# A change to a kernel

A Trainium2 kernel in Tile. Each change is traced through the code before it is run; then its result is given, and at the end why.

## The inputs

From the reference program:

~~~python
kernel_name = 'mk_conv_seq_d2_conv_nchw512_f4ee38'
~~~

The reference program's inputs, by name, type and shape:

~~~text
x: float32 [8, 512, 32, 32]
L0_conv_gn_weight: float32 [512]
L0_conv_gn_bias: float32 [512]
L0_conv_w_qkv: float32 [1536, 512]
L0_conv_b_qkv: float32 [1536]
L0_conv_w_proj: float32 [512, 512]
L0_conv_b_proj: float32 [512]
L1_conv_gamma: float32 [512]
L1_conv_beta: float32 [512]
L1_conv_q_w: float32 [512, 512]
L1_conv_q_b: float32 [512]
L1_conv_k_w: float32 [512, 512]
L1_conv_k_b: float32 [512]
L1_conv_v_w: float32 [512, 512]
L1_conv_v_b: float32 [512]
L1_conv_p_w: float32 [512, 512]
L1_conv_p_b: float32 [512]
~~~

## The kernel

This version passes the check below. Parts that the changes do not touch are left out, as marked.

~~~python
from contextlib import ExitStack
import concourse.bass as bass
import concourse.tile as tile
from concourse import mybir
from concourse.bass import ds, ts
from concourse.masks import make_identity
from concourse._compat import with_exitstack
F32 = mybir.dt.float32
I32 = mybir.dt.int32
AF = mybir.ActivationFunctionType
ALU = mybir.AluOpType
AX = mybir.AxisListType
P = 128
EPS = 1e-5
ORDER = (1, 5, 2, 6, 7, 3, 4)
NBIG = 35
RECIPROCALS_MIN, RECIPROCALS_MAX = 1e-20, 1e20
PARAMS = ["gn_w0", "gn_b0", "bq0", "bk0", "bv0", "bp0", "gn_w1", "gn_b1", "bq1", "bk1", "bv1", "bp1"]
@with_exitstack
def two_attention_blocks_kernel(
    ctx: ExitStack,
    tc: tile.TileContext,
# ... lines 23 to 27 left out
):
    nc = tc.nc
    B, C, T = x.shape
    KC = C // P
    HT = T // 2
    NS = T // P
    const = ctx.enter_context(tc.tile_pool(name="const", bufs=1))
    small = ctx.enter_context(tc.tile_pool(name="small", bufs=3))
    par = const.tile([P, 4 * len(PARAMS)], F32, name="par")
    nc.scalar.dma_start(par, params)
    gm = const.tile([P, 2, P], F32, name="gm")
    nc.scalar.dma_start(gm, gmat.rearrange("l p m -> p l m"))
    ones = const.tile([P, 1], F32, name="ones")
    nc.vector.memset(ones, 1.0)
    fold = const.tile([P, 32], F32, name="fold")
    mhalf = const.tile([P, KC], F32, name="mhalf")
    nc.vector.memset(mhalf, -0.5)
    def matmul(*args, **kw):
        tc.keep_in_program_order(nc.tensor.matmul(*args, **kw))
    def transpose(*args):
        tc.keep_in_program_order(nc.tensor.transpose(*args))
    def pcols(name):
        i = 4 * PARAMS.index(name)
        return par[:, i : i + 4]
    def pcol(name, c):
        return pcols(name)[:, c : c + 1]
    ubias = const.tile([P, KC], F32, name="ubias")
    obias = [const.tile([P, KC], F32, name=f"obias{i}") for i in range(2)]
    dram = ctx.enter_context(tc.tile_pool(name="dram", bufs=1, space=bass.MemoryType.DRAM))
    products = {n: dram.tile([C, C], F32, name=f"product_{n}") for n in "mz"}
    weights = {"q": w[0], "k": w[1], "v": w[2], "p": w[3], **products}
    class GroupNorm:
        def __init__(self, layer, uid, pinned=False, halves=False):
            self.layer, self.uid, self.pinned, self.halves = layer, uid, pinned, halves
            self.mv = small.tile([P, KC, 2], F32, tag="mv", name=f"mv_{uid}")
            self.st = [None] * KC
        def half_stats(self, c, half, xh):
            if self.st[c] is None:
                self.st[c] = small.tile([P, 2, 6], F32, tag="bnst", bufs=8, name=f"bnst_{self.uid}_{c}")
            stats = nc.vector.bn_stats(self.st[c][:, half, :], xh)
            if self.pinned:
                tc.keep_in_program_order(stats)
        def end_stats(self, c):
            nc.vector.bn_aggr(self.mv[:, c, :], self.st[c])
        def stats(self, c, xt):
            for i in range(2):
                self.half_stats(c, i, xt[:, ts(i, HT)])
            self.end_stats(c)
        def over_group(self, ps, rhs):
            for cols in (ts(0, 64), ts(1, 64)) if self.halves else (slice(0, P),):
                matmul(ps[cols, :], gm[:, self.layer, cols], rhs, start=True, stop=True)
        def group_mean(self, ps):
            mean, var = self.mv[:, :, 0], self.mv[:, :, 1]
            self.over_group(ps, mean)
            self.gmean = small.tile([P, KC], F32, tag="gmean", name=f"gmean_{self.uid}")
            nc.vector.tensor_copy(self.gmean, ps)
            d = small.tile([P, KC], F32, tag="d", name=f"d_{self.uid}")
            nc.vector.tensor_sub(d, mean, self.gmean)
            d2 = small.tile([P, KC], F32, tag="d2", name=f"d2_{self.uid}")
            nc.vector.tensor_mul(d2, d, d)
            self.dv = small.tile([P, KC], F32, tag="dv", name=f"dv_{self.uid}")
            nc.vector.tensor_add(self.dv, d2, var)
        def affine(self, ps):
            self.over_group(ps, self.dv)
            ve = small.tile([P, KC], F32, tag="ve", name=f"ve_{self.uid}")
            nc.vector.tensor_scalar(ve, ps, EPS, None, ALU.add)
            rstd = small.tile([P, KC], F32, tag="rstd", name=f"rstd_{self.uid}")
            nc.gpsimd.tensor_tensor(rstd, ve, mhalf, ALU.pow)
            self.s = small.tile([P, KC], F32, tag="s", bufs=4, name=f"s_{self.uid}")
            nc.gpsimd.tensor_tensor(self.s, rstd, pcols(f"gn_w{self.layer}"), ALU.mult)
            ms = small.tile([P, KC], F32, tag="ms", name=f"ms_{self.uid}")
            nc.gpsimd.tensor_tensor(ms, self.gmean, self.s, ALU.mult)
            self.b = small.tile([P, KC], F32, tag="b", bufs=4, name=f"b_{self.uid}")
            nc.gpsimd.tensor_tensor(self.b, pcols(f"gn_b{self.layer}"), ms, ALU.subtract)
        def apply(self, engine, dst, src, c):
            s, b = self.s[:, c : c + 1], self.b[:, c : c + 1]
            if engine is nc.scalar:
                tc.keep_in_program_order(nc.scalar.activation(dst, src, AF.Identity, bias=b, scale=s))
            else:
                engine.tensor_scalar(dst, src, s, b, ALU.mult, ALU.add)
    def left_sums(lo, hi, s124, add, sub):
        n = len(lo)
        s1, s2, s4 = ([f(j) for j in range(n)] for f in s124)
        a11, a21, a12, a22 = [l[0] for l in lo], [l[1] for l in lo], [h[0] for h in hi], [h[1] for h in hi]
        steps = [lambda j=j: add(s1[j], a21[j], a22[j]) for j in range(n)]
        steps += [lambda j=j: sub(s2[j], s1[j], a11[j]) for j in range(n)]
        steps += [lambda j=j: sub(a21[j], a11[j], a21[j]) for j in range(n)]
        steps += [lambda j=j: sub(s4[j], a12[j], s2[j]) for j in range(n)]
        return {1: a11, 2: a12, 3: s4, 4: a22, 5: s1, 6: s2, 7: a21}, steps
    def right_sums(lo, hi, t124, sub):
        n = len(lo)
        t1, t2, t4 = ([f(j) for j in range(n)] for f in t124)
        b11, b12, b21, b22 = [l[0] for l in lo], [l[1] for l in lo], [h[0] for h in hi], [h[1] for h in hi]
        steps = [lambda j=j: sub(t1[j], b12[j], b11[j]) for j in range(n)]
        steps += [lambda j=j: sub(t2[j], b22[j], t1[j]) for j in range(n)]
        steps += [lambda j=j: sub(b12[j], b22[j], b12[j]) for j in range(n)]
        steps += [lambda j=j: sub(t4[j], b21[j], t2[j]) for j in range(n)]
        return {1: b11, 2: b21, 3: b22, 4: t4, 5: t1, 6: t2, 7: b12}, steps
    def main_path(ctx):
        big = ctx.enter_context(tc.tile_pool(name="big", bufs=NBIG))
        wpool = ctx.enter_context(tc.tile_pool(name="wpool", bufs=3))
        upool = ctx.enter_context(tc.tile_pool(name="upool", bufs=1))
        rpool = ctx.enter_context(tc.tile_pool(name="rpool", bufs=2))
        stretches = B * (2 * KC + 1)
        all_rows = dram.tile([stretches, 2, 4, P], F32, name="all_rows")
        taken = []
        apool = ctx.enter_context(tc.tile_pool(name="kept", bufs=2, space=bass.MemoryType.DRAM))
        spool = ctx.enter_context(tc.tile_pool(name="spill", bufs=2, space=bass.MemoryType.DRAM))
        ps_acc = ctx.enter_context(tc.tile_pool(name="ps_acc", bufs=2, space=bass.MemoryType.PSUM))
        def big_tile(name, shape=(P, T)):
            return big.tile(list(shape), F32, tag="big", name=name)
        def pair_tile(name):
            return big_tile(name, (P, 2, HT))
        def acc_tile(name):
            return ps_acc.tile([P, HT], F32, tag="acc", name=name)
        ps_pools = []
        ps_stack = ctx.enter_context(ExitStack())
        def psum_pools(stage, bufs):
            finish()
            ps_stack.close()
            ps_pools[:] = [
                ps_stack.enter_context(
                    tc.tile_pool(name=f"ps_{stage}_{n}", bufs=bufs, space=bass.MemoryType.PSUM)
                ) for n in "abc"
            ]
        def load_x(b, c, what):
            t = big_tile(f"{what}_{b}_{c}")
            nc.sync.dma_start(t, x[b, c * P : (c + 1) * P, :])
            return t
        background = []
        def run_background(n):
            for _ in range(min(n, len(background))):
                background.pop(0)()
        def all_background():
            run_background(len(background))
        tail = []
        def finish():
            while tail:
                tail.pop(0)()
        def wino(uid, mm, done, middle=(6, 2, 5, 7), hooks=(), after=(), back=2, early=None):
# ... lines 168 to 170 left out
            def u_tile(what, i):
                return upool.tile([P, HT], F32, tag=f"{what}{i}", bufs=2 if what == "t" else 1, name=f"{what}{i}_{uid}")
            def upper(t, i, what):
                t[i] = u_tile(what, i)
                nc.vector.tensor_add(t[i], ps["b", i], t1[i])
            def step(p):
                n = bank[p]
                for i in range(2):
                    start = (n, i) not in ps
                    if start:
                        ps[n, i] = ps_pools["abc".index(n)].tile([P, HT], F32, tag="ps", name=f"ps{n}{i}_{uid}")
# ... lines 182 to 196 left out
                    elif p == 3:
                        done(i, 0, 1, ps["c", i], u2[i])
                run_background(back)
                for f in hooks.pop(0) if hooks else ():
                    f()
            step(1)
            finish()
            for p in middle:
                step(p)
            tail.extend([lambda: step(4), lambda: step(3), *after])
        pin = tc.keep_in_program_order
        wdram = {n: dram.tile([P, 7, 2, C // 2], F32, name=f"sums_{n}") for n in weights}
        def weight_factors(t):
            return {p: t[:, ORDER.index(p), :, :] for p in range(1, 8)}
        def prepare(n):
            t = wpool.tile([P, 7, 2, C // 2], F32, tag="w", name=f"prepare_{n}")
            half = lambda kh, mh: weights[n][ts(kh, C // 2), ts(mh, C // 2)].rearrange("(k p) m -> p k m", p=P)
            f = weight_factors(t)
            for p, kh, mh in ((1, 0, 0), (7, 0, 1), (4, 1, 1), (2, 1, 0)):
                load = nc.sync.dma_start(f[p], half(kh, mh))
                if n == "v":
                    tc.keep_in_program_order(load)
            _, steps = left_sums(
                [(f[1], f[7])], [(f[2], f[4])], (lambda j: f[5], lambda j: f[6], lambda j: f[3]),
                lambda *a: tc.keep_in_program_order(nc.vector.tensor_add(*a)),
                lambda *a: tc.keep_in_program_order(nc.vector.tensor_sub(*a)),
            )
            return t, steps
        def keep(n, t):
            return nc.sync.dma_start(wdram[n], t)
        wdram2 = {n: dram.tile([P, 7, 7, P], F32, name=f"sums2_{n}") for n in "qkmvpz"}
        def second_sums(n, t, engine, pin=lambda ins: ins, inside=True):
# ... lines 229 to 233 left out
            else:
                u = wpool.tile([P, 4, 7, P], F32, tag="w", name=f"prepare2_{n}")
                s1, s2, s3, s4 = (u[:, i, :, :] for i in range(4))
            f2 = (a11, a12, s4, a22, s1, s2, s3)
            def store():
                for j, f in enumerate(f2):
                    pin(nc.sync.dma_start(wdram2[n][:, :, j, :], f))
# ... lines 241 to 250 left out
        def keep2(n, t):
            for f in second_sums(n, t, nc.gpsimd, inside=False)[1]:
                f()
# ... lines 254 to 262 left out
        def load_weight(pin=lambda ins: ins):
            n = uses.pop(0) if uses else None
            if n is not None:
                t = wpool.tile([P, 7 * C], F32, tag="w", name=f"w_{n[0]}_{len(uses)}")
# ... lines 267 to 275 left out
        def weight_part(n):
            name, t = loaded.pop(0)
            assert name == n
            return t
        def weight(n):
            return weight_factors(weight_part(n))
        def image_factors(h, uid, sub=nc.vector.tensor_sub):
            tiles = [pair_tile(f"t{i}_{uid}") for i in (1, 2, 4)]
            halves = lambda t: (t[:, :HT], t[:, HT:])
            return right_sums(
                [halves(t) for t in h[:2]], [halves(t) for t in h[2:]],
                [lambda j, t=t: t[:, j, :] for t in tiles], sub,
            )
        def by_channel(wf, hf, uid, done, **kw):
            def mm(p, i, ps, start):
                for k in range(2):
                    matmul(ps, wf[p][:, k, ts(i, P)], hf[p][k], start=start and k == 0, stop=k == 1, skip_group_check=True)
            wino(uid, mm, done, **kw)
        def z_factors():
            t, steps = prepare("z")
            sums = second_sums("z", t, nc.vector, pin, False)[1]
            load = lambda: load_weight(pin)
            return {5: steps, 6: sums[:2], 8: sums[2:4], 12: [sums[4], load, load]}
        def biased(out, bias):
            def done(i, r, c, ps, u):
                oc = 2 * r + i
                dst = out[oc][:, ts(c, HT)]
                if u is None:
                    nc.scalar.activation(dst, ps, AF.Identity, bias=bias[:, oc : oc + 1])
                else:
                    nc.vector.scalar_tensor_tensor(dst, ps, bias[:, oc : oc + 1], u, ALU.add, ALU.add)
            return done
        def channel_tiles(name):
            return [big_tile(f"{name}_{c}") for c in range(KC)]
        def conv(wf, hf, bias, name, **kw):
            out = channel_tiles(name)
            by_channel(wf, hf, name, biased(out, bias), **kw)
            return out
        def inner_factors(hf, uid, pin=lambda ins: ins, engine=nc.gpsimd):
            f, steps = {}, []
            for p in ORDER:
                t = big_tile(f"inner{p}_{uid}", (P, 4, 2 * P))
                t1, t2, t3, t4 = (t[:, i, :] for i in range(4))
                b11, b12, b21, b22 = (hf[p][k][:, ts(i, 2 * P)] for k in range(2) for i in range(2))
                f[p] = {1: b11, 2: b21, 3: b22, 4: t4, 5: t1, 6: t2, 7: t3}
                def make(engine=engine, ops=((t1, b12, b11), (t2, b22, t1), (t3, b22, b12), (t4, b21, t2))):
                    for dst, x, y in ops:
                        pin(engine.tensor_tensor(dst, x, y, ALU.subtract))
                steps.append(make)
            return f, steps
        def query_factors(f, uid):
            t = big_tile(f"inner_{uid}", (P, 4, 2 * P))
            s1, s2, s3, s4 = (t[:, i, :] for i in range(4))
            a11, a21, a12, a22 = (f[k][:, ts(i, 2 * P)] for k in range(2) for i in range(2))
            for dst, x, y, op in (
                (s1, a21, a22, ALU.add), (s2, s1, a11, ALU.subtract), (s3, a11, a21, ALU.subtract),
                (s4, a12, s2, ALU.subtract),
            ):
                tc.keep_in_program_order(nc.gpsimd.tensor_tensor(dst, x, y, op))
            return {1: a11, 2: a12, 3: s4, 4: a22, 5: s1, 6: s2, 7: s3}
        def inner_steps(uid, parity, k, mm, add, y, x, extra, after7, final, early=(), defer=None, flush=None, between=(), order=None):
            ps, tmp = {}, {}
            def bank(n):
                ps[n] = ps_pools["abc".index(n)].tile([P, 2, 2 * P], F32, tag="ps", name=f"ps{n}_{uid}")[:, :k, :]
            def keep_tmp(what, tag):
                tmp[what] = upool.tile([P, 2, 2 * P], F32, tag=f"{tag}{parity}", name=f"{what}_{uid}")[:, :k, :]
                return tmp[what]
            def put(dst, n, at):
                if x is None:
                    (d,) = dst
                    nc.scalar.copy(d, ps[n])
                else:
                    add(dst, ps[n], x(*at))
# ... lines 349 to 386 left out
            def run():
                if order is None:
                    step(1)
                    finish()
                    steps = [6, 5, *between, 2, 7] if between else [6, 2, 5, 7]
                else:
                    three, four, *rest = tail
                    tail.clear()
                    steps = [{-3: three, -4: four}.get(j, j) for j in order] + rest
                for g in early:
                    g()
                for j in steps:
                    j() if callable(j) else step(j)
                for g in after7:
# ... lines 401 to 404 left out
        def conv2(n, f, bias, name, hooks=(), after=(), by_tokens=False, alone=False, own=None):
            out = channel_tiles(name)
            hooks = list(hooks)
            def blocks(places, r, cc):
                if len(places) == 2 and places[0][0] == places[1][0] and places[0][1] < places[1][1]:
                    t = out[2 * places[0][0] + r].rearrange("p (c q n) -> p c q n", c=2, q=2)
                    return [t[:, :, cc, :]]
                return [
                    out[2 * i + r].rearrange("p (c q n) -> p c q n", c=2, q=2)[:, c : c + 1, cc, :] for i, c in places
                ]
            def add(dst, ps, x, parts=None):
                n = max(len(dst), len(x))
                pin = (lambda ins: ins) if parts is None or 0 in parts else tc.keep_in_program_order
                for i in range(n) if parts is None else parts:
                    d = dst[i] if len(dst) == n else dst[0][:, i : i + 1, :]
                    psi = ps[:, i : i + 1, :] if n > 1 else ps
                    xi = x[i] if len(x) == n else x[0][:, i : i + 1, :]
                    if isinstance(d, tuple):
                        d, oc = d
                        nc.vector.scalar_tensor_tensor(d, psi, bias[:, oc : oc + 1], xi, ALU.add, ALU.add)
                    else:
                        pin(nc.vector.tensor_add(d, psi, xi))
            def more(dst, x, y, r, cc):
                (d,), (x,), (y,) = (blocks([at], r, cc) for at in (dst, x, y))
                nc.gpsimd.tensor_tensor(d, x, y, ALU.add)
            def biased_half(i, c):
                if bias is not None:
                    for r in range(2):
                        oc = 2 * i + r
                        t = out[oc][:, ts(c, HT)]
                        tc.keep_in_program_order(nc.scalar.activation(t, t, AF.Identity, bias=bias[:, oc : oc + 1]))
            def pair(s, products, y, x, final, **kw):
                def written(r, cc):
                    to = blocks(y, r, cc)
                    if s < 3 or bias is None:
                        return to
                    return [(t, 2 * i + r) for t, (i, _) in zip(to, y)]
                def weight_of(i, j):
                    if own:
                        return own(products[i], j)
                    return weights2[s // 2][:, (0, 2, 0, 1)[s] + i, j - 1, :]
                def mm(ps, j, start):
                    for i, p in enumerate(products):
                        wt = weight_of(i, j)
                        if not by_tokens:
                            matmul(ps[:, i, :], wt, f[p][j], start=start and i == 0, stop=True, skip_group_check=True)
                            continue
                        for h in range(2):
                            matmul(
                                ps[:, i, ts(h, P)], f[p][j][:, ts(h, P)], wt,
                                start=start and (i, h) == (0, 0), stop=True, skip_group_check=True,
                            )
                def extra(r, cc, read, done):
                    if products == (7,):
                        if read:
                            more((0, 1), (0, 1), (1, 1), r, cc)
                        if done:
                            more((1, 1), (1, 0), (1, 1), r, cc)
# ... lines 463 to 473 left out
            if not own:
                weights2.append(weight_part((n, 1)))
            ahead, end = pair(
                3, (3, 4), [(0, 1), (1, 0)], [(0, 1), (1, 0)], [*load, *after],
                order=(-3, 6, 5, -4, 7, 2) if alone else (-3, 6, -4, 2, 5, 7),
            )
            pair(
                2, (7,), [(1, 0)], [(0, 1)], [lambda: biased_half(1, 1)], flush=second, between=[lambda: ahead(1)],
            )[1]()
            end()
            return out
        def fold_keys(total, red, t):
            tc.keep_in_program_order(
                nc.vector.tensor_reduce(
                    red[:, ts(t, 32)], total.rearrange("p j (c b) -> p (j c) b", b=32), AX.X, ALU.add, apply_transpose=True
                )
            )
        def fold_tile(uid):
            return small.tile([P, 64], F32, tag="red", name=f"red_{uid}")
        def reciprocals(red, n, uid, across, queue):
# ... lines 494 to 497 left out
            recs = small.tile([64, 32], F32, tag="recs", name=f"recs_{uid}")[: 32 * n]
# ... lines 499 to 505 left out
            else:
                r = rpool.tile([P, 2, HT], F32, tag="r", bufs=1, name=f"r_{uid}")[:, :n]
# ... lines 508 to 511 left out
        def attention0(b, q, k, v, a, extra, store=None):
            n = 0
            scaled, behind, waiting, folded = [], [], [], 0
            for hp in range(KC):
                for tb in (0, 1) if hp < KC - 1 or store else (1, 0):
# ... lines 517 to 519 left out
                    for s in range(NS):
                        sc = ps_pools[(0, 2, 1)[n % 3]].tile([P, 2, HT], F32, tag="sc", name=f"sc_{uid}_{s}")
# ... lines 522 to 568 left out
                    def scale(hp=hp, dst=dst, red=red, n=folded, uid=uid, direct=direct, engine=engine, scaled=scaled):
                        r = reciprocals(red, n, uid, False, nc.scalar if direct else nc.sync)
                        scaled.append(lambda: tc.keep_in_program_order(engine.tensor_tensor(dst, dst, r, ALU.mult)))
                        if store:
                            scaled.append(lambda: store(hp))
# ... lines 574 to 582 left out
            return scaled, behind
        def scores1(f, gf, gsteps, first, uid, stats):
            scale = C**-0.5
            e = {(c, cc, r): pair_tile(f"e_{uid}_{c}{cc}{r}") for r in range(2) for c in range(2) for cc in range(2)}
            total = pair_tile(f"sum_{uid}")
            g2 = {1: first}
            def factors(p):
                g2[p] = query_factors(gf[p], f"{p}_{uid}")
            def blocks(at, r, cc):
                return [e[at[1], cc, at[0]][:, :, ts(r, 2 * P)]]
            def add(dst, ps, x):
                nc.vector.tensor_add(dst[0], ps, x[0])
            def more(dst, x, y, r, cc):
                tc.keep_in_program_order(
                    nc.gpsimd.tensor_tensor(blocks(dst, r, cc)[0], blocks(x, r, cc)[0], blocks(y, r, cc)[0], ALU.add)
                )
            def exps(r, c):
                for cc in (1, 0):
                    nc.scalar.activation(e[c, cc, r], e[c, cc, r], AF.Exp, scale=scale)
            def add_up(r, c):
                engine = nc.gpsimd if r == c else nc.vector
                on = lambda *a: lambda: tc.keep_in_program_order(engine.tensor_tensor(*a, ALU.add))
                dst, terms = total[:, r, :], [e[c, cc, r][:, i, :] for cc in range(2) for i in range(2)]
                if r == c:
                    return [on(dst, *terms[:2]), *(on(dst, dst, t) for t in terms[2:])]
                return [on(dst, dst, t) for t in terms]
            def product(s, p, y, x, before, small, after7=(), final=()):
                def mm(ps, j, start):
                    for i in range(2):
                        matmul(
                            ps[:, i, :], f[p][j][:, ts(i, P)], g2[p][j], start=start and i == 0, stop=True, skip_group_check=True
                        )
                def extra(r, cc, read, written):
                    if p == 6 and written:
                        more((0, 1), (1, 0), (1, 1), r, cc)
                    if p == 7 and written:
                        more((1, 1), (1, 0), (1, 1), r, cc)
# ... lines 620 to 623 left out
                run()
            product(0, 1, (1, 0), None, [2], stats[:3] + gsteps[:2])
            product(1, 2, (0, 0), (1, 0), [5], gsteps[2:4], (), [lambda: exps(0, 0)])
            product(2, 5, (1, 1), None, [6, 4], gsteps[4:] + stats[3:5])
            product(3, 6, (1, 0), (1, 0), [7, 3], [])
            product(4, 7, (1, 0), (1, 0), [], stats[5:7])
# ... lines 630 to 636 left out
            on = lambda *a: lambda: tc.keep_in_program_order(nc.gpsimd.tensor_tensor(*a))
            steps = [
                on(dst[cc], x[cc], y[cc], op) for dst, x, y, op in (
                    (b12, b22, b12, ALU.subtract), (t2, b12, b11, ALU.add), (t1, b22, t2, ALU.subtract),
# ... lines 641 to 643 left out
            fs = {1: b11, 2: b21, 3: b22, 4: t4, 5: t1, 6: t2, 7: b12}
            return total, {p: [x[:, i, :] for x in fs[p] for i in range(2)] for p in fs}, steps
        def values1(b, zf, ef, state, xt, uid, hooks):
            last = b == B - 1
            def mm(p, i, ps, start):
                cut = 2 if last and (p, i) == (3, 1) else 1
                for part in range(cut):
                    cols = ts(part, HT // cut)
                    for k in range(4):
                        matmul(
                            ps[:, cols], zf[p][i][:, ts(k, P)], ef[p][k][:, cols],
                            start=start and k == 0, stop=k == 3, skip_group_check=True,
                        )
            def added(xh, o, oc, pin=lambda ins: ins):
                pin(nc.vector.scalar_tensor_tensor(xh, o, obias[1][:, oc : oc + 1], xh, ALU.add, ALU.add))
            def early(i, u):
                xh = xt[i][:, ts(1, HT)]
                nc.vector.tensor_mul(u, u, state["r"][:, 1, :])
                added(xh, u, i)
            def done(i, row, c, ps, u):
# ... lines 664 to 680 left out
                nc.sync.dma_start(dst, xh)
            wino(f"av_{uid}", mm, done, middle=(2, 5, 6, 7), hooks=hooks, back=4, early=early if last else None)
        def norm_hooks(norm, uid):
            return [
                [], [all_background], [lambda: norm.group_mean(acc_tile(f"gmean_{uid}")[:, :KC])],
                [lambda: norm.affine(acc_tile(f"gvar_{uid}")[:, :KC])],
            ]
        def by_head(v):
            return lambda s, head: v[head // 2][:, s * P + head % 2 * 64 : s * P + head % 2 * 64 + 64]
        def raw(n, i):
            ts_ = [pair_tile(f"raw{n}_{h}") for h in range(2)]
            for kc in range(KC):
                nc.sync.dma_start(ts_[kc // 2][:, kc % 2, :], w[i, ts(kc, P), :])
            return [ts_[kc // 2][:, kc % 2, :] for kc in range(KC)]
        def ps_tile(n, name):
            return acc_tile(name) if n == "acc" else ps_pools["abc".index(n)].tile([P, HT], F32, tag="ps", name=name)
        def spread(f, n):
            for i in range(n):
                f(i, nc.scalar.copy if i % 2 else nc.vector.tensor_copy)
        ident = []
        def natural(wt, nm, banks, cut=1):
            ts_ = [pair_tile(f"nat{nm}_{h}") for h in range(2)]
            t = [ts_[o // 2][:, o % 2, :] for o in range(KC)]
            pt = [ps_tile(banks[o // 2], f"tr_w{nm}_{o}") for o in range(KC)]
            for kc in range(KC):
                for o in range(KC):
                    transpose(pt[o][:, ts(kc, P)], wt[kc][:, ts(o, P)], ident[0])
            for h in range(cut):
                spread(lambda o, copy: tc.keep_in_program_order(copy(t[o][:, ts(h, C // cut)], pt[o][:, ts(h, C // cut)])), KC)
            return t
        def product(lhs, rhs, nm, hooks=(), banks="aaaa", defer=False):
            hooks = dict(hooks)
            ts_ = [pair_tile(f"prod{nm}_{h}") for h in range(2)]
            def part(ic):
                ps = ps_tile(banks[ic], f"ps_w{nm}_{ic}")
                for kc in range(KC):
                    matmul(ps, lhs[kc][:, ts(ic, P)], rhs[kc], start=(kc == 0), stop=(kc == KC - 1))
                    if ic * KC + kc in hooks:
                        hooks[ic * KC + kc]()
                nc.scalar.copy(ts_[ic // 2][:, ic % 2, :], ps)
                if ic % 2:
                    nc.sync.dma_start(
                        products[nm][ts(ic // 2, C // 2), :].rearrange("(kc p) o -> p kc o", p=P), ts_[ic // 2]
                    )
            for ic in range(KC - defer):
                part(ic)
            if defer:
                tail.append(lambda: part(KC - 1))
        def bias_products(lhs):
            n = len(lhs)
            ps = ps_tile("c", "ps_bias")
            for kc in range(KC):
                for i, (m, vec) in enumerate(lhs):
                    matmul(ps[32 * i : 32 * i + 1, :], pcol(vec, kc), m[kc], start=(kc == 0), stop=(kc == KC - 1))
            row = big_tile("bias_rows")
            rows = dram.tile([n, C], F32, name="bias_rows_dram")
            for i in range(n):
                nc.vector.tensor_copy(row[32 * i : 32 * i + 1, :C], ps[32 * i : 32 * i + 1, :])
            nc.sync.dma_start(rows, row[0 : 32 * n : 32, :C])
            cols = const.tile([P, n, KC], F32, name="bias_cols")
            for i in range(n):
                nc.sync.dma_start(cols[:, i, :], rows[i].rearrange("(c p) -> p c", p=P))
            return [cols[:, i, :] for i in range(n)]
        def prologue():
            ident.append(rpool.tile([P, P], F32, tag="ident", bufs=1, name="ident"))
            make_identity(nc, ident[0])
            nc.vector.tensor_reduce(fold, ident[0].rearrange("p (g b) -> p b g", g=4), AX.X, ALU.add)
            raw_k = raw("k", 5)
            raw_q = raw("q", 4)
            h0 = [load_x(0, c, "h0") for c in range(KC)]
            first = {n: prepare(n) for n in "qk"}
            raw_v, raw_p0, raw_p = raw("v", 6), raw("p0", 3), raw("p", 7)
            first["v"] = prepare("v")
            wk = natural(raw_k, "k", ("a", "b"))
            wq = natural(raw_q, "q", ("c", "acc"), 2)
            norm = GroupNorm(0, "0_0", pinned=True)
            for c in range(KC):
                norm.stats(c, h0[c])
            hf, steps = image_factors(h0, "h0_0")
            def normed():
                norm.affine(acc_tile("gvar_0_0")[:, :KC])
                for c in range(KC):
                    norm.apply(nc.scalar if c % 2 else nc.gpsimd, h0[c], h0[c], c)
            product(
                wq, wk, "m", {7: lambda: norm.group_mean(acc_tile("gmean_0_0")[:, :KC]), 9: normed},
            )
            inner, ih = inner_factors(hf, "h0_0", tc.keep_in_program_order)
            ahead = list(first["q"][1])
            background.extend([*steps[:2], ahead[0], steps[2], steps[3], ahead[1], *steps[4:6], ahead[2], *steps[6:], ahead[3]])
            background.extend([*first["k"][1], ih[6], *ih[:6]])
            q = conv(weight_factors(first["q"][0]), hf, pcols("bq0"), "q0_0", middle=(2, 5, 6, 7), back=4)
            finish()
            all_background()
            wv = natural(raw_v, "v", ("a", "acc"))
            _, q_sums = second_sums("q", first["q"][0], nc.vector)
            for f in q_sums:
                f()
            wk2, k_sums = second_sums("k", first["k"][0], nc.vector)
            for f in k_sums[:4]:
                f()
            bias = bias_products([(wk, "bq1"), (raw_p, "bv1"), (raw_p0, "bv0")])
            norm1, x1, made = GroupNorm(0, "0_1", halves=True), [load_x(1, c, "x1") for c in range(KC)], {}
            for f in (k_sums[4], *first["v"][1]):
                f()
            for c in range(KC):
                norm1.stats(c, x1[c])
            product(wv, raw_p, "z", banks="bbbc", defer=True)
            def ready(n):
                made[n] = prepare(n)
            def sum_up(n):
                for f in made[n][1]:
                    f()
            wv2, v_sums = second_sums("v", first["v"][0], nc.gpsimd)
            k = conv2(
                "k", inner, None, "k0_0",
                [v_sums, [lambda: ready("m")], [], [lambda: sum_up("m")]], own=wk2,
            )
            m_sums = second_sums("m", made["m"][0], nc.gpsimd)[1]
            v = conv2(
                "v", inner, None, "v0_0", [m_sums, [], [], []], by_tokens=True, own=wv2,
            )
            p0, p0_steps = prepare("p")
            load = lambda: load_weight(pin)
            p_sums = second_sums("p", p0, nc.vector, pin, False)[1]
            _, _, mean, affine = norm_hooks(norm1, "0_1")
            later = {
                0: mean, 1: [*affine, *p0_steps, lambda: pin(keep("p", p0))], 2: p_sums[:1], 4: [p_sums[1], load],
                6: p_sums[2:3], 8: p_sums[3:4], 12: [
                    p_sums[4], load, load,
                    lambda: pin(nc.vector.tensor_copy(ubias, bias[0])),
                    lambda: pin(nc.vector.tensor_add(obias[1], bias[1], pcols("bp1"))),
                    lambda: pin(nc.vector.tensor_add(obias[0], bias[2], pcols("bp0"))),
                ],
            }
            return by_head(v), q, k, norm1, later
        psum_pools("first", 2)
        v, q, k, norm0, later = prologue()
        spills = {}
        def load_again(b, c, what):
            t = big_tile(f"{what}_{b}_{c}")
            nc.sync.dma_start(t, spills[b][c])
            return t
        def begun(load, norm, b, what):
            t = [None] * KC
            def start(c):
                t[c] = load(b, c, what)
            return (
                t, [lambda c=c: start(c) for c in range(KC)],
                [lambda c=c: norm.apply(nc.scalar, t[c], t[c], c) for c in range(KC)],
            )
        here = lambda *t: tc.keep_in_program_order(nc.vector.tensor_sub(*t))
        def factors_ahead(h, loads, applies, uid):
            made, hooks = {}, [[] for _ in range(5)]
            def begin():
                for f in loads:
                    f()
                hf, t = image_factors(h, uid, here)
                made["inner"], inner = inner_factors(hf, uid)
                hooks[1] += applies[:1]
                hooks[2] += [applies[1], inner[0], *t[:2]]
                hooks[3] += [*applies[2:], inner[1], *t[2:]]
                hooks[4] += [*inner[2:4], lambda: background.extend(inner[4:])]
            hooks[0].append(begin)
            return hooks, made
        def projection(b, af, xt, hooks=()):
            norm = GroupNorm(1, f"1_{b}", pinned=b > 0)
            stats, rest = [], []
            def residual(i, r, c, ps, u):
                oc = 2 * r + i
                xh = xt[oc][:, ts(c, HT)]
                tc.keep_in_program_order(
                    nc.vector.scalar_tensor_tensor(xh, ps, obias[0][:, oc : oc + 1], xh, ALU.add, ALU.add)
                )
                if (r, c) == (1, 1):
                    rest.append(lambda: tc.keep_in_program_order(nc.vector.tensor_add(xh, xh, u)))
                elif u is not None:
                    nc.vector.tensor_add(xh, xh, u)
                stats.append(lambda: norm.half_stats(oc, c, xh))
                if c == 1 - r:
                    stats.append(lambda: norm.end_stats(oc))
            def add_rest():
                for f in rest:
                    f()
            def store():
                spills[b] = spool.tile([KC, P, T], F32, tag="spill", name=f"spill_{b}")
                for c in range(KC):
                    nc.sync.dma_start(spills[b][c], xt[c])
            by_channel(
                weight("p"), af, f"p_{b}", residual, middle=(5, 6, 7, 2), hooks=[[], [], hooks, [], [add_rest]],
                after=[load_weight, store],
            )
            return norm, stats
        def projection2(b, inner, hooks):
            norm = GroupNorm(1, f"1_{b}", halves=True)
            y = conv2("p", inner, obias[0], f"p_{b}", hooks, alone=True)
            xt = [load_x(b, c, "x") for c in range(KC)]
            def residual(c):
                nc.gpsimd.tensor_tensor(xt[c], xt[c], y[c], ALU.add)
            def store():
                spills[b] = spool.tile([KC, P, T], F32, tag="spill", name=f"spill_{b}")
                for c in range(KC):
                    nc.sync.dma_start(spills[b][c], xt[c])
            stats = [lambda c=c: norm.stats(c, xt[c]) for c in range(KC)]
            applies = [lambda c=c: norm.apply(nc.scalar, xt[c], xt[c], c) for c in range(KC)]
            _, _, (mean,), (affine,) = norm_hooks(norm, f"1_{b}")
            return xt, {
                0: [lambda c=c: residual(c) for c in range(KC)], 1: [*stats, store], 3: [mean], 4: [affine], 7: applies[:2], 9: applies[2:],
            }
        def values(b, f, hooks=()):
            norm = None
            if b + 1 < B:
                norm = GroupNorm(0, f"0_{b + 1}", pinned=b == 1)
                if b == 1:
                    xs = []
                    hooks = [*hooks, *([[]] * (4 - len(hooks)))]
                    hooks[0] = [*hooks[0], lambda: xs.extend(load_x(2, c, "ahead") for c in range(KC))]
                    for i in range(2):
                        hooks[i + 2] = [*hooks[i + 2], *(lambda c=c: norm.stats(c, xs[c]) for c in (2 * i, 2 * i + 1))]
                else:
                    for c in range(KC):
                        background.append(lambda c=c: norm.stats(c, load_x(b + 1, c, "ahead")))
            v = conv2("v", f, None, f"v0_{b}", hooks, by_tokens=True)
            return by_head(v), norm
        def keys_and_queries(b, f, norm, loads, factors, q_hooks):
            mean, affine = [], []
            if norm:
                mean.append(lambda: norm.group_mean(acc_tile(f"gmean_0_{b + 1}")[:, :KC]))
                affine.append(lambda: norm.affine(acc_tile(f"gvar_0_{b + 1}")[:, :KC]))
            k = conv2("k", f, None, f"k0_{b}", [[all_background, *mean], loads, affine, factors])
            q = conv2("q", f, pcols("bq0"), f"q0_{b}", q_hooks)
            return q, k
        def layer1_scores(b, inner, hooks=()):
            g = conv2("m", inner, ubias, f"g1_{b}", hooks)
            stiles = [pair_tile(f"sg{i}_{b}") for i in (1, 2, 4)]
            halves = lambda t: (t[:, :HT], t[:, HT:])
            gf, gsteps = left_sums(
                [halves(t) for t in g[:2]], [halves(t) for t in g[2:]], [lambda j, t=t: t[:, j, :] for t in stiles],
                lambda *a: tc.keep_in_program_order(nc.vector.tensor_add(*a)),
                lambda *a: tc.keep_in_program_order(nc.vector.tensor_sub(*a)),
            )
            return gf, gsteps
        def layer1_rest(b, inner, gf, gsteps, stats, hooks, ahead):
            first = query_factors(gf[1], f"1_1_{b}")
            total, ef, esteps = scores1(inner, gf, gsteps, first, f"1_{b}", stats)
            state, red = {}, fold_tile(f"1_{b}")
            def sums():
                state["r"] = reciprocals(red, 1, f"1_{b}", True, nc.sync)
            z = conv2(
                "z", inner, None, f"z1_{b}", [hooks[0], [*hooks[1], *esteps[:2]], hooks[2], [*hooks[3], *esteps[2:]]],
                after=[lambda: [f() for f in zsteps[:4]], lambda: background.extend(zsteps[4:])], by_tokens=True,
            )
            all_background()
            fold_keys(total, red, 0)
            tail.insert(0, sums)
            xt = [load_again(b, c, "x") for c in range(KC)]
            stiles = [pair_tile(f"sz{i}_{b}") for i in (1, 2, 4)]
            halves = lambda i, h: (z[i][:, ts(h, HT)], z[2 + i][:, ts(h, HT)])
            zf, zsteps = left_sums(
                [halves(i, 0) for i in range(2)], [halves(i, 1) for i in range(2)],
                [lambda j, t=t: t[:, j, :] for t in stiles],
                lambda *a: tc.keep_in_program_order(nc.vector.tensor_add(*a)),
                lambda *a: tc.keep_in_program_order(nc.vector.tensor_sub(*a)),
            )
            values1(b, zf, ef, state, xt, f"1_{b}", ahead)
        x1, plan = None, {}
        for b in range(B):
            extra = [[] for _ in range(2 * 2 * KC)]
            for i, fs in later.items():
                extra[i] += fs
            later = {}
            last = b + 1 == B
            if b > 0:
                h, uid = x1, f"h1_{b - 1}"
            else:
                h, loads, applies = begun(load_x, norm0, 1, "h0")
                uid = "h0_1"
                for f in loads:
                    f()
                plan = {2 * c + 3: [f] for c, f in enumerate(applies)}
            for i, fs in [*plan.items(), *(z_factors().items() if b == 1 else ())]:
                extra[i] += fs
            a = channel_tiles(f"a0_{b}")
            hf, t = image_factors(h, uid, here)
            inner, ih = inner_factors(hf, uid, tc.keep_in_program_order)
            V = nc.vector
            af, steps = image_factors(a, f"a_{b}", here)
            if last:
                plan = {9: t[:2], 11: t[2:4], 13: [*t[4:6], *steps[:2]], 15: [*t[6:], *steps[2:4]]}
            else:
                plan = {
                    9: [*t[:2], lambda: ih[0](V)], 11: [*t[2:4], lambda: ih[1](V), lambda: ih[3](V)],
                    13: [lambda: ih[2](V)], 15: t[4:],
                }
            for i, fs in plan.items():
                extra[i] += fs
            psum_pools(f"attention_{b}", 1)
            if last:
                scaled, behind = attention0(b, q, k, v, a, extra)
                psum_pools(f"products_{b}", 2)
                tail.extend([*behind, lambda: [f() for f in steps[4:7]]])
                xt = [load_x(b, c, "x") for c in range(KC)]
                for f in ih:
                    f()
                norm1, stats = projection(b, af, xt, [lambda: [f() for f in scaled], steps[7]])
                gf, gsteps = layer1_scores(b - 1, inner)
                _, _, mean, affine = norm_hooks(norm1, f"1_{b}")
                h, loads, applies = begun(load_again, norm1, b, "h1")
                ahead = [loads, *([f] for f in applies)]
                layer1_rest(b - 1, inner, gf, gsteps, stats, [mean, affine, [], []], ahead)
                break
            kept = apool.tile([KC, P, T], F32, tag="kept", name=f"kept_{b}")
            scaled, behind = attention0(b, q, k, v, a, extra, lambda hp: nc.sync.dma_start(kept[hp], a[hp]))
            for f in ih[4:]:
                f()
            psum_pools(f"products_{b}", 2)
            tail.extend(behind)
            if b > 0:
                gf, gsteps = layer1_scores(b - 1, inner)
                h, loads, applies = begun(load_x, norm0, b + 1, "h0")
                ahead, made = factors_ahead(h, loads, applies, f"h0_{b + 1}")
                ahead[0][:0], ahead[3][:0] = scaled[:1], scaled[1:]
                layer1_rest(b - 1, inner, gf, gsteps, [], [[]] * 4, ahead)
                v, norm0 = values(b + 1, made["inner"])
                inner = made["inner"]
            else:
                v, norm0 = values(1, inner, [[], [], [], [lambda: [f() for f in scaled]]])
            again = [None] * KC
            def load_a(c):
                again[c] = big_tile(f"again_{b}_{c}")
                nc.sync.dma_start(again[c], kept[c])
            inner_a = {}
            def factors_of_a():
                af, t = image_factors(again, f"a_{b}")
                f, ia = inner_factors(af, f"a_{b}", tc.keep_in_program_order)
                inner_a.update(f)
                for f in (*t[:2], ia[0]):
                    f()
                q_hooks[0] += [ia[1], *t[2:4], ia[2]]
                q_hooks[1] += [ia[3], *t[4:6]]
                q_hooks[3] += [ia[4]]
                p_hooks[0] += [*t[6:], ia[5], ia[6]]
            q_hooks, p_hooks = ([[] for _ in range(4)] for _ in range(2))
            q, k = keys_and_queries(
                b + 1, inner, norm0, [lambda c=c: load_a(c) for c in range(KC)], [factors_of_a], q_hooks
            )
            x1, plan = projection2(b, inner_a, p_hooks)
        hf, steps = image_factors(h, f"h1_{B - 1}")
        inner, sums2 = inner_factors(hf, f"h1_{B - 1}")
        for f in steps + sums2:
            f()
        gf, gsteps = layer1_scores(B - 1, inner)
        layer1_rest(B - 1, inner, gf, gsteps, [], [[]] * 4, ())
        finish()
        assert len(taken) == stretches
        every = big_tile("every_row", (P, stretches * 8))
        nc.sync.dma_start(every, all_rows.rearrange("s j i n -> (s j i n)").rearrange("(p m) -> p m", p=P))
        good = small.tile([P, 2], F32, tag="good", name="good")
        for i, (op, limit, within) in enumerate(
            ((ALU.min, RECIPROCALS_MIN, ALU.is_ge), (ALU.add, RECIPROCALS_MAX, ALU.is_le))
        ):
            extreme = small.tile([P, 1], F32, tag="extreme", name=f"extreme{i}")
            nc.vector.tensor_reduce(extreme, every, AX.X, op)
            nc.vector.tensor_scalar(good[:, i : i + 1], extreme, limit, None, within)
        both = small.tile([P, 1], F32, tag="both", name="both")
        nc.vector.tensor_mul(both, good[:, 0:1], good[:, 1:2])
        ps = acc_tile("ps_good")
        matmul(ps[0:1, 0:1], both, ones, start=True, stop=True)
        nc.vector.tensor_scalar(flag, ps[0:1, 0:1], -1.0, float(P), ALU.mult, ALU.add)
    def general_path(b, ctx):
        imgs = ctx.enter_context(tc.tile_pool(name="gimg", bufs=1))
        qkpool = ctx.enter_context(tc.tile_pool(name="gqka", bufs=1))
        work = ctx.enter_context(tc.tile_pool(name="gwork", bufs=2))
        ps_sc = ctx.enter_context(tc.tile_pool(name="gps_sc", bufs=2, space=bass.MemoryType.PSUM))
        ps_acc = ctx.enter_context(tc.tile_pool(name="gps_acc", bufs=2, space=bass.MemoryType.PSUM))
        wpool = ctx.enter_context(tc.tile_pool(name="gw", bufs=2))
        ident = qkpool.tile([P, P], F32, tag="ident", name="g_ident")
        make_identity(nc, ident)
        def weight(n):
            t = wpool.tile([P, KC, C], F32, tag="w", name=f"g_w_{n}")
            nc.sync.dma_start(t, weights[n].rearrange("(kc p) o -> p kc o", p=P))
            return t
        def acc_tile(name):
            return ps_acc.tile([P, HT], F32, tag="acc", name=name)
        def normed(layer, xt):
            norm = GroupNorm(layer, f"general_{layer}")
            for c in range(KC):
                norm.stats(c, xt[c])
            norm.group_mean(acc_tile(f"g_gmean_{layer}")[:, :KC])
            norm.affine(acc_tile(f"g_gvar_{layer}")[:, :KC])
            h = [imgs.tile([P, T], F32, tag=f"h{c}", name=f"g_h{layer}_{c}") for c in range(KC)]
            for c in range(KC):
                norm.apply(nc.vector, h[c], xt[c], c)
            return h
        def by_channel(wt, h, biases, name):
            t = [qkpool.tile([P, T], F32, tag=f"{name}{oc}", name=f"g_{name}_{oc}") for oc in range(KC)]
            for oc in range(KC):
                for th in range(2):
                    ps = acc_tile(f"g_ps_{name}_{oc}_{th}")
                    for kc in range(KC):
                        nc.tensor.matmul(
                            ps, wt[:, kc, ts(oc, P)], h[kc][:, ts(th, HT)], start=(kc == 0), stop=(kc == KC - 1)
                        )
                    nc.vector.tensor_scalar(t[oc][:, ts(th, HT)], ps, biases[:, oc : oc + 1], None, ALU.add)
            return t
        def by_token(wt, h, name):
            t = qkpool.tile([P, NS, C], F32, tag="v", name=f"g_{name}")
            for s in range(NS):
                ps = acc_tile(f"g_ps_{name}_{s}")
                for kc in range(KC):
                    nc.tensor.matmul(ps, h[kc][:, ts(s, P)], wt[:, kc, :], start=(kc == 0), stop=(kc == KC - 1))
                nc.vector.tensor_copy(t[:, s, :], ps)
            return t
        def softmax_transposed(score, scale, uid):
            sc = ps_sc.tile([P, T], F32, tag="sc", name=f"g_sc_{uid}")
            for sh in range(2):
                score(sc[:, ts(sh, HT)], sh)
            top = work.tile([P, 1], F32, tag="top", name=f"g_top_{uid}")
            nc.vector.tensor_reduce(top, sc, AX.X, ALU.max)
            ntop = work.tile([P, 1], F32, tag="ntop", name=f"g_ntop_{uid}")
            nc.vector.tensor_scalar(ntop, top, -scale, None, ALU.mult)
            e = work.tile([P, T], F32, tag="e", name=f"g_e_{uid}")
            rsum = work.tile([P, 1], F32, tag="rsum", name=f"g_rsum_{uid}")
            nc.scalar.activation(e, sc, AF.Exp, bias=ntop, scale=scale, accum_out=rsum)
            rinv = work.tile([P, 1], F32, tag="rinv", name=f"g_rinv_{uid}")
            nc.vector.reciprocal(rinv, rsum)
            nc.vector.tensor_scalar(e, e, rinv, None, ALU.mult)
            eT = work.tile([P, NS, P], F32, tag="eT", name=f"g_eT_{uid}")
            for g in range(NS // 4):
                pt = acc_tile(f"g_tr_{uid}_{g}")
                for j in range(4):
                    nc.tensor.transpose(pt[:, ts(j, P)], e[:, ts(4 * g + j, P)], ident)
                nc.vector.tensor_copy(eT[:, ts(g, 4), :], pt.rearrange("p (a b) -> p a b", a=4))
            return eT
        xt = [imgs.tile([P, T], F32, tag=f"x{c}", name=f"g_x_{c}") for c in range(KC)]
        for c in range(KC):
            nc.sync.dma_start(xt[c], x[ds(b, 1), c * P : (c + 1) * P, :].rearrange("b p t -> (b p) t"))
        h = normed(0, xt)
        q = by_channel(weight("q"), h, pcols("bq0"), "q")
        k = by_channel(weight("k"), h, pcols("bk0"), "k")
        v = by_token(weight("v"), h, "v0")
        a = [qkpool.tile([P, T], F32, tag=f"a{c}", name=f"g_a_{c}") for c in range(KC)]
# ... lines 1122 to 1126 left out
                    def score(dst, sh, rows=rows):
                        nc.tensor.matmul(dst, q[hp][rows, ts(t, P)], k[hp][rows, ts(sh, HT)], start=True, stop=True)
# ... lines 1129 to 1149 left out
            def score(dst, sh):
                for kc in range(KC):
                    nc.tensor.matmul(
                        dst, g[kc][:, ts(t, P)], h[kc][:, ts(sh, HT)], start=(kc == 0), stop=(kc == KC - 1)
                    )
# ... lines 1155 to 1165 left out
    flag = const.tile([1, 1], I32, name="flag")
# ... lines 1167 to 1172 left out
def kernel(**inputs):
# ... lines 1174 to 1177 left out
    B, C, H, W = x.shape
    NH, KC = 8, C // P
# ... lines 1180 to 1200 left out
    args = [nc.dram_tensor(n, a.shape, mybir.dt.from_np(a.dtype), kind="ExternalInput").ap() for n, a in arrays.items()]
    args.append(nc.dram_tensor("out", (B, C, H * W), F32, kind="ExternalOutput").ap())
# ... lines 1203 to 1207 left out
~~~

## The check

Each version is built for the chip and then run in the instruction-level simulator with its race detector on. The run must end, and the outputs must be finite and agree with the reference within bounds. A version can fail by a data race, a semaphore race, a deadlock, NaN or inf, wrong values, a read of memory that it has not written, or a refusal by the build. The simulator fills memory that was never written with NaN and refuses most reads of bytes that still belong to an earlier tile. Tile gives a tile its slot at its first write; tiles of one tag take their slots in the order in which the code first writes them, while other ready work may be reordered; a deadlock over slots is found when the kernel is built.

## Change 1, to the kernel above

~~~diff
--- before.py
+++ after.py
@@ -768,7 +768,7 @@
             ahead = list(first["q"][1])
             background.extend([*steps[:2], ahead[0], steps[2], steps[3], ahead[1], *steps[4:6], ahead[2], *steps[6:], ahead[3]])
             background.extend([*first["k"][1], ih[6], *ih[:6]])
-            q = conv(weight_factors(first["q"][0]), hf, pcols("bq0"), "q0_0", middle=(2, 5, 6, 7), back=4)
+            q = conv(weight_factors(first["q"][0]), hf, pcols("bq0"), "q0_0", middle=(2, 5, 6, 7), back=6)
             finish()
             all_background()
             wv = natural(raw_v, "v", ("a", "acc"))
@@ -985,7 +985,7 @@
                 gf, gsteps = layer1_scores(b - 1, inner)
                 _, _, mean, affine = norm_hooks(norm1, f"1_{b}")
                 h, loads, applies = begun(load_again, norm1, b, "h1")
-                ahead = [loads, *([f] for f in applies)]
+                ahead, made = factors_ahead(h, loads, applies, f"h1_{b}")
                 layer1_rest(b - 1, inner, gf, gsteps, stats, [mean, affine, [], []], ahead)
                 break
             kept = apool.tile([KC, P, T], F32, tag="kept", name=f"kept_{b}")
@@ -1024,11 +1024,7 @@
                 b + 1, inner, norm0, [lambda c=c: load_a(c) for c in range(KC)], [factors_of_a], q_hooks
             )
             x1, plan = projection2(b, inner_a, p_hooks)
-        hf, steps = image_factors(h, f"h1_{B - 1}")
-        inner, sums2 = inner_factors(hf, f"h1_{B - 1}")
-        for f in steps + sums2:
-            f()
-        gf, gsteps = layer1_scores(B - 1, inner)
+        gf, gsteps = layer1_scores(B - 1, made["inner"])
         layer1_rest(B - 1, inner, gf, gsteps, [], [[]] * 4, ())
         finish()
         assert len(taken) == stretches
~~~

### Trace

1. Hunks, in order.
 - Prologue: `back=4` becomes `back=6` in the `q0_0` conv, so `background` drains faster.
 - Last block: `ahead = [loads, *([f] for f in applies)]` becomes `factors_ahead(...)`. Three `t*` tiles and seven `inner*` tiles of tag `big` (35 slots) are now created inside `values1`.
 - After the loop: `image_factors`, `inner_factors`, their calls and the rebinding of `inner` go away. `layer1_scores` now gets `made["inner"]`; the `layer1_rest(B - 1, inner, ...)` line is unchanged.

2. `back=6`. The list holds 8 image steps, 4 of `first["q"]`, 4 of `first["k"]` and 7 `ih`: 23 entries. At 4 per step the order is the same as at 6. The first two steps now run 12 entries instead of 8, in the same sequence, and `all_background()` clears any remainder. Hidden parts of `wino` aside, earlier emission of the same producers cannot miss a consumer.

3. Hook order in `factors_ahead`. Does anything read `norm1.s` or `h` before it is set? `begin` runs the loads first, so `t[c]` exists before `image_factors(h, ...)`. The affine is a hook of the `z` conv, `[mean, affine, [], []]`, before `values1`. `inner[0]` needs `h[0]`, `h[1]` only, and `applies[0]`, `applies[1]` precede it. `t[2:]` follows `applies[2:]`. `inner[4:]` goes to `background` and is popped by step(1) of the `m` conv and by the tail's step(4), which `finish()` runs after that step(1). Step(1) reads only the `[1]` entries of factors 1 and 5. Production order closes.

4. Name check on `inner`. Who binds it at the final `layer1_rest(B - 1, inner, ...)`? The removed line `inner, sums2 = inner_factors(hf, f"h1_{B - 1}")` did. Now the latest binding is in the last loop trip: `inner, ih = inner_factors(hf, uid, ...)` with `uid = f"h1_{b - 1}"`, the factors of image B-2. Inside `layer1_rest`, `scores1(inner, ...)` and `conv2("z", inner, ...)` both read it. So the last image's scores would pair its own `g` with image B-2's activations, and its z would come from image B-2. This is a definite logical error.

5. Lifetimes. Those old factors consist of 4 `h` tiles, 3 `t*` tiles and 7 `inner*` tiles: 14 slots of `big`. Formerly their last reader was the `z` conv of image B-2. Now they have readers in the final `layer1_rest`, so all 14 remain held throughout `values1(B-2)` and beyond.

6. Does `values1(B-2)` fit? Held on entry: old 14, `e` 8 and `z` 4. The `ef` factors also list `t1`, `t2`, `t4`, each as two pair tiles; their allocation is in lines left out, and if they come from `big` they add 6. `total` is released after `fold_keys`. That makes 32 of 35, leaving 3.

7. First-write order of what follows, as the code writes it: `xt` four (`load_again` in `layer1_rest`), then, in `hooks[0]` inside step(1) of `values1`, four `h` loads. Only afterwards does `finish()` run z's tail, whose `zsteps[:4]` first write the `sz1` and `sz2` tiles. Thus, with the `r` pair tile that `sums` writes first at the head of that tail, `sz1` is tenth in line.

8. PE order is pinned: 1, 2, 5, 6, 7. Step 1 releases `b11` (2 slots) and step 2 releases `b21` (2 slots). Slots obtainable before step 5: 3+4 = 7. Step 5 reads `zf[5] = s1`, which lives in `sz1` and needs 10. The `xt` tiles are not released before their residual and output, and each `z` tile still holds a half needed later. Step 5 would wait for a slot that only steps at or behind step 5 can free.

9. Is the same line safe in the earlier code? There the 14 old slots were released after the `z` conv, giving 17 free slots against a need of 10. The earlier non-last trips with `b > 0` likewise rebind `inner = made["inner"]`, the line missing here.

10. Correction to the certainty of step 8: if the hidden three pairs are not in `big`, 9 slots are free at entry and this point passes; the result would then be finite values from the wrong image. `flag` tests only reciprocal ranges, so it gives no reason to expect the general path to repair them.

11. Ranking. The stale `inner` is certain on every schedule. A slot cycle, found while building, would be met before any value comparison, and the count favours it: 14 extra held slots in a pool of 35. Forecast: failure by slot deadlock, with wrong values as the alternative.

Verdict before the run: it deadlocks (chance of passing: 3 in 100).

### Result

The version deadlocked.

~~~text
DeadlockException: Deadlock detected!
Tile h1_7_3_16528 (needed by I-16529, InstDMACopy from kernel.py::821) is waiting for a slot of tag 'big' of pool 'big' (bufs=35); all of that tag's slots are held by e_1_6_001_16020, e_1_6_011_16021, e_1_6_101_16022, e_1_6_111_16023, h1_7_0_16522, h1_7_1_16524, h1_7_2_16526, inner1_h1_6_15088, inner2_h1_6_15090, inner3_h1_6_15093, inner4_h1_6_15094, inner5_h1_6_15089, inner6_h1_6_15091, inner7_h1_6_15092, t1_1_6_0_16284, t1_1_6_1_16285, t1_h1_6_15085, t2_1_6_0_16286, t2_1_6_1_16287, t2_h1_6_15086, t4_1_6_0_16288, t4_1_6_1_16289, t4_h1_6_15087, x_6_0_15073, x_6_0_16497, x_6_1_15075, x_6_1_1649 [cut]
Tile w_z_0_16765 (needed by I-16766, InstDMACopy from kernel.py::271) is waiting for a slot of tag 'w' of pool 'wpool' (bufs=3); all of that tag's slots are held by w_m_2_16424, w_m_3_16038, w_z_1_16560.
If the tiles on a line above must be live at the same time, raise bufs= for their tag or give some of them another tag.
  line 1199, in kernel: with tile.TileContext(nc) as tc:
~~~

## Trying a fix

Steps 4 to 8 found it: `h1_7_3` is eighth in line against step 8's seven slots. The seven `inner*_h1_6`, three `t*_h1_6` and four older `x_6` tiles are step 5's 14, partly inferred because the list is cut. The final `layer1_rest` must take `made["inner"]`.

~~~diff
--- before.py
+++ after.py
@@ -1026,5 +1026,5 @@
             x1, plan = projection2(b, inner_a, p_hooks)
         gf, gsteps = layer1_scores(B - 1, made["inner"])
-        layer1_rest(B - 1, inner, gf, gsteps, [], [[]] * 4, ())
+        layer1_rest(B - 1, made["inner"], gf, gsteps, [], [[]] * 4, ())
         finish()
         assert len(taken) == stretches
~~~

The last image's scores and z then read its own factors, and the 14 old slots end with the z conv, leaving 17 free against ten needed before step 5. The wait for `w_z_0` should go with the stalled `m` conv. Three `t*` and seven `inner*` tiles still open during `values1`; earlier trips do the same, so a second slot cycle is unlikely. `back=6` is untested in simulation. Chance of passing: 88 in 100.

The patched version passed the check.

The pass confirms that reading `made["inner"]` in the final call removes the slot cycle, and the outputs, image B-1's among them, agree with the reference within bounds; the patched version was not run on a chip. It cures the fault and gives up no part of the change. The `back=6` hunk passed only together with the rest, so it is not proven alone. No other printed call keeps a stale `inner`.

## Why change 1 failed

By the check's text, tiles of one tag get their slots in written order; the message and the pass show that a slot stays taken until its tile's last reader has run. Before the change, the deleted tail rebound `inner`, so the last readers of the old factors were in image B-2's z conv. The stale name moved them to the final call, behind the very loads that wanted their slots.

On a chip. The build stops while the instructions are being ordered, so no program exists and nothing reaches a chip.

The trace in hindsight. The forecast of a deadlock was right. Step 4 found the stale name and step 5 turned it into held slots; these two decided it.

Step 8's seven slots agree with the message, though the build stopped at the eighth tile, two ahead of the `sz1` that the step named. Step 6 left the origin of six tiles open; the message lists them in `big`, which closes the doubt in step 10.

Steps 2, 3, 6 and 8 leaned on left-out lines. The wrong values of step 4 were never reached, since the build stopped first; the patched version cannot give them, because its final call reads the last image's own factors.

To carry over. When a change deletes a block that rebinds a name, find every later use of that name and what the older binding holds. In a slot pool, a stale use also keeps the old tiles live, so recount the slots at each allocation before that last reader.
